# A change to a kernel

A Trainium2 kernel in raw Bass. Each change is traced through the code before it is run; then its result is given, and at the end why.

## The inputs

The reference program's inputs, by name, type and shape:

~~~text
x: float32 [6250, 256]
src: int32 [100000]
dst: int32 [100000]
edge_attr_64: float32 [100000, 64]
edge_type_6: int32 [100000]
edge_weight: float32 [100000]
node_type_3: int32 [6250]
L0_gnn_ln_g: float32 [256]
L0_gnn_ln_b: float32 [256]
L0_gnn_Wq: float32 [256, 256]
L0_gnn_bq: float32 [256]
L0_gnn_Wk: float32 [256, 256]
L0_gnn_bk: float32 [256]
L0_gnn_Wv: float32 [256, 256]
L0_gnn_bv: float32 [256]
L0_gnn_Wo: float32 [256, 256]
L0_gnn_bo: float32 [256]
L0_gnn_Wdk: float32 [256, 64]
L0_gnn_bdk: float32 [256]
L0_gnn_Wdv: float32 [256, 64]
L0_gnn_bdv: float32 [256]
L1_gnn_Wk: float32 [3, 256, 256]
L1_gnn_bk: float32 [3, 256]
L1_gnn_Wq: float32 [3, 256, 256]
L1_gnn_bq: float32 [3, 256]
L1_gnn_Wv: float32 [3, 256, 256]
L1_gnn_bv: float32 [3, 256]
L1_gnn_Wa: float32 [3, 256, 256]
L1_gnn_ba: float32 [3, 256]
L1_gnn_rel_pri: float32 [6, 4]
L1_gnn_rel_att: float32 [6, 4, 64, 64]
L1_gnn_rel_msg: float32 [6, 4, 64, 64]
L1_gnn_skip: float32 [3]
L1_gnn_ln_g: float32 [3, 256]
L1_gnn_ln_b: float32 [3, 256]
~~~

## The kernel

This version passes the check below. Parts that the changes do not touch are left out, as marked.

~~~python
from contextlib import ExitStack
import numpy as np
import concourse.bass as bass
from concourse import mybir
F32 = mybir.dt.float32
F32R = mybir.dt.float32r
BF16 = mybir.dt.bfloat16
I32 = mybir.dt.int32
ALU = mybir.AluOpType
ACT = mybir.ActivationFunctionType
AX = mybir.AxisListType.X
ds = bass.ds
P = 128
N, E, D, R = 6250, 100000, 256, 64
TYPES, RELS, HEADS = 3, 6, 4
DK = D // HEADS
HALF = D // P
EPS = 1e-5
CUTOFF = 5.0
SUB = 21
SEG = SUB * RELS
PER_GROUP = 6
GROUP = SUB * PER_GROUP
GROUPS = -(-N // GROUP)
SUBS = GROUPS * PER_GROUP
# ... lines 26 to 28 left out
PER_PART = 800
EP = P * PER_PART
REAL_PARTS = E // PER_PART
T0, T1 = 4, 3
CH0, CH1 = T0 * P, T1 * P
U = 8
BIG = 2.0 ** 100
FLOOR = -1e25
MIN_STEPS = 3
PARTS = 3
# ... lines 39 to 46 left out
    def slot(self, depth):
        return self.off % depth
    def prev(self, n=1):
        return Item(self.i, self.off - n, self.unroll)
    def count(self, lag=0, per=1, extra=0):
        if isinstance(self.i, int):
            return (self.unroll * self.i + self.off + 1 - lag) * per + extra
        return self.i * (self.unroll * per) + ((self.off + 1 - lag) * per + extra)
# ... lines 55 to 59 left out
def wait(eng, sem, item, lag=0, per=1, extra=0):
    value = item.count(lag, per, extra)
    if not (isinstance(value, int) and value <= 0):
        eng.wait_ge(sem, value)
def hold(eng, held, sem, value):
    eng.wait_ge(sem, value)
    eng.sem_inc(held, 1)
# ... lines 67 to 87 left out
def run_chunks(eng, steps, stages):
    most = max(lag for lag, _ in stages)
    for s in range(2 * U):
        for lag, f in stages:
            if s >= lag:
                f(Item(s // U, s % U - lag, U))
    with eng.Fori(2, steps) as i:
        for u in range(U):
            for lag, f in stages:
                f(Item(i, u - lag, U))
    for e in range(most):
        for lag, f in stages:
            if e < lag:
                f(Item(steps, e - lag, U))
def halves(ap):
    return ap.rearrange("(c p) n -> p c n", p=P)
def build(nc, x, rec, edge_feat_t, node_type, w0, out):
    with ExitStack() as top:
        def sem(name):
            return nc.alloc_semaphore(name=name)
        def sems(name, n):
            return [sem(f"{name}{k}") for k in range(n)]
        def keep(name, shape, dt=F32):
            return top.enter_context(nc.sbuf_tensor(name, shape, dt))
# ... lines 112 to 125 left out
        iota = keep("iota", [P, GROUP])
        eps, one, minus_big = keep("eps", [P, 1]), keep("one", [P, 1]), keep("minus_big", [P, 1])
# ... lines 128 to 132 left out
        before = nc.snapshot_sems()
# ... lines 134 to 138 left out
        c.update(w1=w1, w1_loaded=w1_loaded)
# ... lines 140 to 145 left out
def prepare(nc, c):
    sem = c["sem"]
    w0 = c["w0"]
    ROW = PER_PART // MINI
    with ExitStack() as ctx:
        def sb(name, shape, dt=F32):
            return ctx.enter_context(nc.sbuf_tensor(name, shape, dt))
        rec_in = sb("rec_in", [P, PER_PART, 4], I32)
        rec_out = sb("rec_out", [P, PER_PART, 4])
        key = sb("key", [P, PER_PART])
# ... lines 156 to 163 left out
        junk = sb("junk", [P, 2, REAL_PARTS])
# ... lines 165 to 182 left out
        zeros = sb("sort_zeros", [GROUP, GROUPS])
# ... lines 184 to 201 left out
        filled = sem("prep_filled")
# ... lines 203 to 213 left out
        with nc.Block() as block:
# ... lines 215 to 278 left out
            def _(dve):
# ... lines 280 to 321 left out
                dst, src, kind = rec_in[:, :, 1], rec_in[:, :, 0], rec_in[:, :, 2]
# ... lines 323 to 411 left out
def nodes_0(nc, c):
    sem, sems = c["sem"], c["sems"]
    w0 = c["w0"]
    UN = 4
    with ExitStack() as ctx:
        def sb(name, shape, dt=F32):
            return ctx.enter_context(nc.sbuf_tensor(name, shape, dt))
        def ps(name, shape):
            return ctx.enter_context(nc.psum_tensor(name, shape, F32))
# ... lines 421 to 454 left out
        held = sem("node0_held")
        with nc.Block() as block:
            @block.sync
            def _(sp):
# ... lines 459 to 486 left out
            def _(pool):
# ... lines 488 to 503 left out
            def _(act):
                act.wait_ge(w_loaded, 80)
                def root(a):
                    def f(it):
                        k = it.slot(4)
                        wait(act, mean_ready[a], it)
                        wait(act, shift_ready[a], it, 4)
                        act.activation(std[a][k][:], mv[a][k][:, 1:2], ACT.Sqrt,
                                       bias=c["eps"][0:GROUP, :]).then_inc(std_ready[a], 1)
                    return f
                def relu(it):
# ... lines 515 to 518 left out
                    act.activation(hs[k][:], xs[k][:], ACT.Relu, bias=shift[0][k][:],
                                   scale=rstd[0][k][:]).then_inc(h_ready, 1)
                def norm(it):
# ... lines 522 to 524 left out
                    act.activation(xn[k][:], hs[k][:], ACT.Identity, bias=shift[1][k][:],
                                   scale=rstd[1][k][:]).then_inc(xn_ready, 1)
                def affine(it):
# ... lines 528 to 530 left out
                    for j in range(HALF):
                        act.activation(xnT[k][:, j, :], xnT_p[k % 2][:, j, :], ACT.Identity, bias=beta_t[:, j:j + 1],
                                       scale=gamma_t[:, j:j + 1]).then_inc(xnT_ready, 1)
# ... lines 534 to 546 left out
            def _(dve):
# ... lines 548 to 557 left out
                    def f(it):
                        k = it.slot(4)
                        if a == 0:
                            wait_slot(dve, x_loaded, it)
                        else:
                            wait(dve, h_ready, it)
                        dve.bn_stats(stat[a][k][:], src[k][:]).then_inc(stat_ready[a], 1)
                    return f
                def moments(a):
                    def f(it):
                        k = it.slot(4)
                        wait(dve, stat_ready[a], it)
                        dve.sem_inc(held, 1)
                        wait(dve, shift_ready[a], it, 4)
                        dve.sem_inc(held, 1)
                        dve.bn_aggr(mv[a][k][:], stat[a][k][:]).then_inc(mean_ready[a], 1)
                    return f
                def inverse(a):
                    def f(it):
                        k = it.slot(4)
                        wait(dve, std_ready[a], it)
                        wait(dve, h_ready if a == 0 else xn_ready, it, 4)
                        dve.reciprocal(rstd[a][k][:], std[a][k][:]).then_inc(rstd_ready[a], 1)
                    return f
                def offset(a):
                    def f(it):
                        k = it.slot(4)
                        wait(dve, rstd_ready[a], it)
                        dve.scalar_tensor_tensor(shift[a][k][:], mv[a][k][:, 0:1], -1.0, rstd[a][k][:],
                                                 ALU.mult, ALU.mult).then_inc(shift_ready[a], 1)
# ... lines 588 to 607 left out
            def _(pe):
# ... lines 609 to 629 left out
def edges_0(nc, c):
    sem, sems = c["sem"], c["sems"]
    w0 = c["w0"]
    with ExitStack() as ctx:
        def sb(name, shape, dt=F32):
            return ctx.enter_context(nc.sbuf_tensor(name, shape, dt))
        def ps(name, shape):
            return ctx.enter_context(nc.psum_tensor(name, shape, F32))
        LAST = 96
# ... lines 639 to 642 left out
        rec = [sb(f"rec{k}", [P, T0, 4]) for k in range(U)]
        feat = [sb(f"feat{k}", [R, CH0]) for k in range(U)]
        parts = [sb(f"parts{k}", [P, CH0], F32R) for k in range(2)]
        lead = [sb(f"feat_lead{k}", [LAST + 1, CH0], F32R) for k in range(2)]
        ones = sb("edge_ones", [LAST + 1 - R, CH0])
# ... lines 648 to 650 left out
        local = [sb(f"local{k}", [P, T0]) for k in range(2)]
        hot = [sb(f"hot{k}", [P, T0, GROUP]) for k in range(4)]
        hotT = [sb(f"hotT{k}", [GROUP, T0, P], BF16) for k in range(2)]
# ... lines 654 to 661 left out
        qe_p = ps("qe_p", [P, T0, D])
        hotT_p = ps("hotT_p", [GROUP, T0, P])
        sum_p = ps("sum_p", [GROUP, 2, D])
        w_loaded, filled = sem("w_edge_loaded"), sem("edge0_filled")
# ... lines 666 to 668 left out
        local_ready, hot_ready = sem("local_ready"), sem("hot_ready")
        hotT_turned, hotT_ready = sem("hotT_turned"), sem("hotT_ready")
# ... lines 671 to 674 left out
        stored, held = sem("total_stored"), sem("edge0_held")
        LOADS = 3
        def first_of(s):
            return q_blk[s][:, PARTS * D:Q_ROW].bitcast(F32)
        with nc.Block() as block:
            @block.sync
            def _(sp):
# ... lines 682 to 685 left out
                steps = chunk_steps(sp, c["steps0"])
# ... lines 687 to 733 left out
            def _(pool):
                steps = chunk_steps(pool, c["steps0"])
                def gather(it):
# ... lines 737 to 756 left out
            def _(act):
                steps = chunk_steps(act, c["steps0"])
# ... lines 759 to 782 left out
            def _(dve):
# ... lines 784 to 799 left out
                steps = chunk_steps(dve, c["steps0"])
                def locate(it):
                    k, s = it.slot(2), it.slot(U)
                    wait_slot(dve, loaded, it, LOADS)
                    wait(dve, total_ready, it, U)
                    last = s if isinstance(it.i, int) and it.index == 0 else it.prev().slot(U)
                    dve.tensor_scalar(keep[s][:], first_of(s)[0:GROUP], first_of(last)[0:GROUP], None, ALU.is_equal)
                    wait(dve, hot_ready, it, 2)
                    dve.tensor_scalar(local[k][:], rec[s][:, :, 1], first_of(s), None,
                                      ALU.subtract).then_inc(local_ready, 1)
                def one_hot(it):
                    wait(dve, local_ready, it)
                    wait(dve, msg_summed, it, 4)
                    dve.tensor_tensor(hot[it.slot(4)][:],
                                      c["iota"][:].rearrange("p (o n) -> p o n", o=1).to_broadcast([P, T0, GROUP]),
                                      local[it.slot(2)][:].rearrange("p (t o) -> p t o", o=1).to_broadcast(
                                          [P, T0, GROUP]), ALU.is_equal).then_inc(hot_ready, 1)
                def q_times_k(it):
# ... lines 818 to 821 left out
                def scores(it):
# ... lines 823 to 838 left out
                def weights(it):
# ... lines 840 to 853 left out
            def _(pe):
                pe.wait_ge(w_ready, 1)
                steps = chunk_steps(pe, c["steps0"])
# ... lines 857 to 871 left out
                def q_of_edges(it):
# ... lines 873 to 889 left out
def nodes_1(nc, c):
    sem, sems = c["sem"], c["sems"]
    w0 = c["w0"]
    UN = 4
    KINDS = TYPES * HALF
    with ExitStack() as ctx:
        def sb(name, shape, dt=F32):
            return ctx.enter_context(nc.sbuf_tensor(name, shape, dt))
        def ps(name, shape):
            return ctx.enter_context(nc.psum_tensor(name, shape, F32))
# ... lines 900 to 902 left out
        bias = sb("b_kvq", [P, TYPES, 3 * D])
# ... lines 904 to 920 left out
        qrel = [sb(f"qrel{k}", [P, RELS * D]) for k in range(2)]
# ... lines 922 to 941 left out
        held = sem("node1_held")
        qrel_rows = c["qrel_d"].rearrange("(n r) d -> n (r d)", r=RELS)
        def rounds(eng, sem_list, it, depth, per=16):
# ... lines 945 to 949 left out
        with nc.Block() as block:
            @block.sync
            def _(sp):
# ... lines 953 to 955 left out
                def load_in(it):
                    k = it.slot(UN)
                    rows = ds(it.index * P, P)
# ... lines 959 to 961 left out
                def load_out(it):
                    k = it.slot(UN)
                    rows = ds(it.index * P, P)
# ... lines 965 to 970 left out
                def store_x(it):
                    k = it.slot(UN)
                    rows = ds(it.index * P, P)
# ... lines 974 to 983 left out
            def _(pool):
                def gather(it):
# ... lines 986 to 1013 left out
            def _(act):
# ... lines 1015 to 1033 left out
                def h_lead(it):
# ... lines 1035 to 1037 left out
                    act.copy(hT_lead[k][:], hT_p[:]).then_inc(hT_lead_ready, 1)
                def q_lead(it):
# ... lines 1040 to 1042 left out
                    act.copy(qT_lead[k][:], qT_p).then_inc(qT_lead_ready, 1)
# ... lines 1044 to 1053 left out
            def _(dve):
# ... lines 1055 to 1059 left out
                dve.tensor_tensor(w_rest[:], w_raw[:], w_lead[:], ALU.subtract).then_inc(w_ready, 1)
                dve.wait_ge(scaled, RELS * HALF)
                dve.wait_ge(w_lead_ready, 2)
                dve.tensor_tensor(a_rest[:], a_raw[:], a_lead[:], ALU.subtract).then_inc(w_ready, 1)
# ... lines 1064 to 1077 left out
                def scale(it):
# ... lines 1079 to 1085 left out
                def h_rest(it):
# ... lines 1087 to 1089 left out
                    dve.tensor_tensor(hT_rest[k][:], hT_p[:], hT_lead[k][:], ALU.subtract).then_inc(hT_split, 1)
# ... lines 1091 to 1107 left out
                def q_rest(it):
# ... lines 1109 to 1111 left out
                    dve.tensor_tensor(qT_rest[k][:], qT_p, qT_lead[k][:], ALU.subtract).then_inc(qT_split, 1)
                def rel_out(it):
# ... lines 1114 to 1116 left out
                    dve.tensor_copy(qrel[k][:, 0:2 * D], rel_p[0][:].rearrange("n r d -> n (r d)")).then_inc(rel_dve, 1)
# ... lines 1118 to 1120 left out
            def _(pe):
# ... lines 1122 to 1143 left out
                def project(it):
# ... lines 1145 to 1150 left out
                    def sum_parts(dst, cols):
                        for a in range(HALF):
                            lead, rest = hT_lead[k][:, a, :], hT_rest[k][:, a, :]
# ... lines 1154 to 1159 left out
                    sum_parts(kv_p[:], slice(0, 2 * D)).then_inc(kv_summed, 1)
                    wait(pe, qT_split, it, 1)
                    sum_parts(q_p[:, 0, :], slice(2 * D, 3 * D)).then_inc(q_summed, 1)
# ... lines 1163 to 1167 left out
                def relate(it):
# ... lines 1169 to 1172 left out
                    for pair in range(PAIRS):
                        rels = slice(2 * pair, 2 * pair + 2)
# ... lines 1175 to 1177 left out
                            pe.matmul(dst, qT_lead[k][:, a, :], a_rest[:, a, rels, :], start=False, stop=False)
                            ins = pe.matmul(dst, qT_rest[k][:, a, :], a_lead[:, a, rels, :], start=False, stop=True)
                    ins.then_inc(rel_summed, 1)
                run_stages(pe, BATCHES, ((6, turn_q), (2, out_project), (4, turn_h), (5, project), (1, turn_agg),
                                         (7, relate)), UN)
def edges_1(nc, c):
    sem, sems = c["sem"], c["sems"]
    w0 = c["w0"]
    with ExitStack() as ctx:
        def sb(name, shape, dt=F32):
# ... lines 1188 to 1211 stand in the diff
        drop = [sb(f"drop{k}", [SEG, HEADS]) for k in range(U)]
        fade = [sb(f"fade{k}", [SEG, HEADS]) for k in range(U)]
        diff = [sb(f"diff{k}", [P, T1, HEADS]) for k in range(2)]
        capped = [sb(f"capped{k}", [P, T1, HEADS]) for k in range(2)]
        wv = [sb(f"wv{k}", [P, T1, HEADS, DK + 1]) for k in range(2)]
# ... lines 1217 to 1229 stand in the diff
        top_ready, old_ready, peak_ready, drop_ready = sem("top_ready"), sem("old_ready"), sem("peak_ready"), sem("drop_ready")
        of_edge_ready, diff_ready, capped_ready = sem("peak_of_edge"), sem("diff_ready"), sem("capped_ready")
# ... lines 1232 to 1242 stand in the diff
                used = [sp.alloc_register(f"used1{k}") for k in range(U)]
                sp.reg_mov(blk, 0)
                sp.reg_mov(k_in, 0)
                def load(it):
                    k = it.slot(U)
                    b = sp.snap(blk, min_val=0, max_val=SUBS)
                    sp.reg_load((first, n), c["runs1"][0:1, ds(b, 1), :])
                    sp.reg_mul(at, k_in, CH1 // MINI)
                    sp.reg_add(at, at, first)
                    sp.reg_mul(at, at, MINI)
                    edge = sp.snap(at, min_val=0, max_val=EP - CH1)
                    sp.reg_alu(row, blk, SUBS - 1, ALU.min)
                    sub = sp.snap(row, min_val=0, max_val=SUBS - 1)
# ... lines 1256 to 1261 left out
                    sp.dma_start(qrel[k][:], c["qrel_d"][ds(sub * SEG, SEG), :]).then_inc(loaded[k], 16)
                    sp.dma_start(key[k][:], c["key_d"][:, ds(edge, CH1)].to_broadcast([SEG, CH1])
                                 ).then_inc(loaded[k], 16)
                    sp.dma_start(par[k][:], w0["par1"][ds(flag * P, P), ds(sub * 3, 3)]).then_inc(loaded[k], 16)
# ... lines 1266 to 1269 left out
                    sp.reg_alu(blk, blk, SUBS, ALU.min)
                    sp.reg_alu(done, 1, done, ALU.subtract)
                    sp.reg_mul(k_in, k_in, done)
                def store(it):
                    k = it.slot(U)
                    b = sp.snap(used[k], min_val=0, max_val=SUBS)
                    wait(sp, acc_ready, it)
                    sp.sem_inc(held, 1)
                    wait(sp, stored, it, 1, per=16)
                    sp.sem_inc(held, 1)
                    sp.dma_start(c["acc_d"][ds(b * SEG, SEG), :], acc[k][:].rearrange("s h e -> s (h e)")
                                 ).then_inc(stored, 16)
                run_chunks(sp, steps, ((0, load), (6, store)))
                sp.wait_ge(stored, Item(steps, -1, U).count(per=16))
# ... lines 1284 to 1299 stand in the diff
                    pool.sem_inc(held, 1)
                    wait(pool, wv_ready, it, U)
                    pool.sem_inc(held, 1)
                    for t in range(T1):
                        pool.indirect_dma_start(
                            kv[k][:, t, :], None, c["kv1_d"],
                            bass.IndirectOffsetOnAxis(ap=rec[k][:, t, 0:1].bitcast(I32), axis=0)
                        ).then_inc(gathered[k], 16)
                def fade_acc(it):
                    s, last = it.slot(U), it.prev().slot(U)
                    hold(pool, held, fade_ready, it.count())
                    wait(pool, acc_ready, it, 1)
# ... lines 1312 to 1348 stand in the diff
                        for h in range(HEADS):
# ... lines 1350 to 1374 stand in the diff
                    wait_slot(dve, gathered, it, T1)
                    wait(dve, score_ready, it, 2)
                    dve.tensor_tensor(qk[k][:].rearrange("p t h e -> p t (h e)"), qe_p[:, 0:T1, :], kv[s][:, :, 0:D],
                                      ALU.mult).then_inc(qk_ready, 1)
                def scores(it):
# ... lines 1380 to 1429 stand in the diff
                    wait(dve, top_ready, it, per=HEADS)
                    wait(dve, of_edge_ready, it, U)
                    dve.scalar_tensor_tensor(peak[s][:], top[s][:], FLOOR, old[s][:], ALU.max,
                                             ALU.max).then_inc(peak_ready, 1)
                def peak_drop(it):
                    s = it.slot(U)
                    wait(dve, peak_ready, it)
                    wait(dve, fade_ready, it, U)
                    dve.tensor_tensor(drop[s][:], old[s][:], peak[s][:], ALU.subtract).then_inc(drop_ready, 1)
                def below_peak(it):
                    wait(dve, of_edge_ready, it)
                    wait(dve, capped_ready, it, 2)
                    dve.tensor_tensor(diff[it.slot(2)][:], score[it.slot(4)][:], peak_p[:],
                                      ALU.subtract).then_inc(diff_ready, 1)
# ... lines 1444 to 1488 stand in the diff
                    k = it.slot(4)
# ... lines 1490 to 1496 stand in the diff
                    k, s = it.slot(2), it.slot(U)
                    wait(pe, wv_ready, it)
                    wait(pe, hot_ready, it)
                    wait(pe, acc_ready, it, 1)
                    for t in range(T1):
# ... lines 1502 to 1508 stand in the diff
    w0 = c["w0"]
    UN = 4
    KINDS = TYPES * HALF
    ROW = HEADS * (DK + 1)
    with ExitStack() as ctx:
        def sb(name, shape, dt=F32):
            return ctx.enter_context(nc.sbuf_tensor(name, shape, dt))
        def ps(name, shape):
            return ctx.enter_context(nc.psum_tensor(name, shape, F32))
# ... lines 1518 to 1533 left out
        count = [sb(f"count{k}", [P, 1]) for k in range(UN)]
# ... lines 1535 to 1565 left out
        stored, held = sems("out_stored", UN), sem("out_held")
# ... lines 1567 to 1576 left out
        with nc.Block() as block:
            @block.sync
            def _(sp):
                for dst, src in ((m_rel[:], w0["m_rel"]), (w_raw[:], w0["w_a"].rearrange("(a p) n -> p a n", p=P)),
# ... lines 1581 to 1583 left out
                    sp.dma_start(dst, src).then_inc(w_loaded, 16)
                def load_in(it):
                    k = it.slot(UN)
                    rows = ds(it.index * P, P)
                    rounds(sp, gathered, it)
                    sp.sem_inc(held, 1)
                    sp.dma_start(who_in[k][:], c["who_d"][rows, :]).then_inc(who_in_loaded[k], 16)
                def load_x(it):
                    k = it.slot(UN)
                    rows = ds(it.index * P, P)
                    wait(sp, under_ready, it, UN)
                    sp.sem_inc(held, 1)
                    sp.dma_start(x1h1[k][:], c["x1h1_d"][rows, :]).then_inc(x_loaded[k], 16)
                def load_out(it):
                    k = it.slot(UN)
                    rows = ds(it.index * P, P)
                    rounds(sp, stored, it)
                    sp.sem_inc(held, 1)
                    sp.dma_start(who_out[k][:], c["who_d"][rows, :]).then_inc(who_out_loaded[k], 16)
# ... lines 1603 to 1606 left out
            def _(pool):
                kind = pool.alloc_register("kind_pool")
                pool.wait_ge(w_ready, 2)
                def gather(it):
# ... lines 1611 to 1644 left out
            def _(act):
                act.wait_ge(w_loaded, 16 * WEIGHTS)
                act.activation(gain[:], skip[:], ACT.Sigmoid).then_inc(gain_ready, 1)
                def mean_out(it):
                    k = it.slot(2)
                    wait(act, tT_summed, it, 2)
                    for pair in range(PAIRS):
                        act.wait_ge(meanT_turned, it.count(1, PAIRS, pair + 1))
                        act.copy(meanT[k][:, 2 * pair:2 * pair + 2], meanT_p[pair][:]).then_inc(meanT_ready, 1)
# ... lines 1654 to 1663 left out
                def norm(it):
# ... lines 1665 to 1667 left out
                    act.activation(normed[k][:], mixed[k][:], ACT.Identity, bias=shift[k][:],
                                   scale=rstd_here[k][:]).then_inc(normed_ready, 1)
                run_stages(act, BATCHES, ((2, mean_out), (5, norm), (3, sum_out), (4, root)), UN)
            @block.vector
            def _(dve):
# ... lines 1673 to 1691 left out
                def inverses(it):
# ... lines 1693 to 1698 left out
                    dve.tensor_reduce(count[s][:], here[k][:], AX, ALU.add).then_inc(count_ready, 1)
                def means(it):
# ... lines 1701 to 1703 left out
                    wait(dve, meanT_turned, it, 2, per=PAIRS)
                    dve.tensor_tensor(mean[k][:].rearrange("n r (h e) -> n (r h) e", e=DK), of_heads(s)[:, :, 0:DK],
                                      inv[k][:].rearrange("n (m o) -> n m o", o=1).to_broadcast(
                                          [P, RELS * HEADS, DK]), ALU.mult).then_inc(mean_ready, 1)
                def at_least_one(it):
# ... lines 1709 to 1712 left out
                    dve.tensor_scalar(most[k][:], count[k][:], 1.0, None, ALU.max).then_inc(most_ready, 1)
# ... lines 1714 to 1717 left out
                    dve.tensor_scalar(absent[k][:], count[k][:], 0.5, None, ALU.is_lt).then_inc(present_ready, 1)
# ... lines 1719 to 1772 left out
                def scale(it):
# ... lines 1774 to 1793 left out
            def _(pe):
# ... lines 1795 to 1797 left out
                def turn(it):
                    k = it.slot(2)
                    wait(pe, mean_ready, it)
                    for pair in range(PAIRS):
                        if not (isinstance(it.i, int) and it.index == 0):
                            pe.wait_ge(meanT_ready, it.count(2, PAIRS, pair + 1))
# ... lines 1804 to 1808 left out
                def relate(it):
                    k = it.slot(2)
                    wait(pe, meanT_ready, it, per=PAIRS)
# ... lines 1812 to 1827 left out
def device_arrays(a):
    def f(name):
        return np.ascontiguousarray(a[name])
    def padded(v, n, fill=0):
        out = np.full((n,) + v.shape[1:], fill, v.dtype)
        out[:v.shape[0]] = v
        return out
    rec = np.empty((EP, 4), np.int32)
    rec[:, 0] = padded(f("src").astype(np.int32, copy=False), EP)
    rec[:, 1] = padded(f("dst").astype(np.int32, copy=False), EP, RELS * N)
    rec[:, 2] = padded(f("edge_type_6").astype(np.int32, copy=False), EP)
    rec[:, 3] = padded(f("edge_weight"), EP).view(np.int32)
    a_rel, m_rel = np.zeros((P, HALF, RELS, P), np.float32), np.zeros((P, RELS, HALF, P), np.float32)
    prior = np.empty((P, HALF, RELS), np.float32)
    for h in range(HEADS):
        rows = slice(h % 2 * DK, h % 2 * DK + DK)
        for r in range(RELS):
            a_rel[rows, h // 2, r, rows] = f("L1_gnn_rel_att")[r, h].T
# ... lines 1846 to 1852 stand in the diff
    for h in range(HEADS):
        spread_head[:, h, h, :] = 1.0
    return {
        "x": padded(f("x"), NP),
        "rec": rec,
        "edge_feat_t": np.ascontiguousarray(padded(f("edge_attr_64"), EP).T),
        "node_type": padded(f("node_type_3").astype(np.int32, copy=False), NP)[None, :],
        "w_qkv": np.concatenate([f("L0_gnn_Wq").T, f("L0_gnn_Wk").T, f("L0_gnn_Wv").T], 1),
        "b_qkv": np.concatenate([f("L0_gnn_bq"), f("L0_gnn_bk"), f("L0_gnn_bv")])[None, :],
        "b_o": f("L0_gnn_bo")[None, :],
        "gamma_t": np.ascontiguousarray(f("L0_gnn_ln_g").reshape(HALF, P).T),
        "beta_t": np.ascontiguousarray(f("L0_gnn_ln_b").reshape(HALF, P).T),
        "w_edge": np.concatenate([f("L0_gnn_Wdk").T, f("L0_gnn_Wdv").T], 1),
        "b_edge": np.concatenate([f("L0_gnn_bdk"), f("L0_gnn_bdv")])[None, :],
# ... lines 1867 to 1900 left out
~~~

## The check

Each version is built for the chip and then run in the instruction-level simulator with its race detector on. The run must end, and the outputs must be finite and agree with the reference within bounds. A version can fail by a data race, a semaphore race, a deadlock, NaN or inf, wrong values, a read of memory that it has not written, or a refusal by the build. The simulator fills memory that was never written with NaN and refuses most reads of bytes that still belong to an earlier tile.

## Change 1, to the kernel above

~~~diff
--- before.py
+++ after.py
@@ -1188,24 +1188,26 @@
             return ctx.enter_context(nc.sbuf_tensor(name, shape, dt))
         def ps(name, shape, dt=F32):
             return ctx.enter_context(nc.psum_tensor(name, shape, dt))
-        spread_head = sb("spread_head", [HEADS * PARTS, HEADS, SEG], BF16)
+        LANE = 32
+        spread_head = sb("spread_head", [T1 * LANE, HEADS, SEG], BF16)
+        zeros = sb("edge1_zeros", [P, T1, HEADS])
         identity = sb("ident_bf16", [P, P], BF16)
+        WARM = 6
+        ones = sb("warm_ones", [P, D], BF16)
         rec = [sb(f"rec1{k}", [P, T1, 4]) for k in range(U)]
         key = [sb(f"key{k}", [SEG, CH1]) for k in range(U)]
         qrel = [sb(f"qrel1{k}", [SEG, D]) for k in range(U)]
         par = [sb(f"par1{k}", [P, 3]) for k in range(U)]
         kv = [sb(f"kv1c{k}", [P, T1, 2 * D]) for k in range(U)]
-        dist = [sb(f"dist{k}", [SEG, CH1]) for k in range(2)]
-        mask = [sb(f"mask{k}", [SEG, CH1]) for k in range(4)]
-        local = [sb(f"local1{k}", [P, T1]) for k in range(2)]
+        far = [sb(f"far{k}", [SEG, T1, P]) for k in range(4)]
         hot = [sb(f"hot1{k}", [P, T1, SEG]) for k in range(U)]
-        hotT = [sb(f"hotT1{k}", [SEG, CH1]) for k in range(4)]
+        hotT = [sb(f"hotT1{k}", [SEG, T1, P]) for k in range(4)]
         qk = [sb(f"qk1{k}", [P, T1, HEADS, DK]) for k in range(2)]
         score = [sb(f"score{k}", [P, T1, HEADS]) for k in range(4)]
-        rest = [[sb(f"score_rest{k}{j}", [P, T1, HEADS]) for j in range(PARTS - 1)] for k in range(2)]
-        parts = [sb(f"score_parts{k}", [P, T1, PARTS, HEADS], BF16) for k in range(2)]
-        partsT = [sb(f"score_partsT{k}", [PARTS * HEADS, CH1], BF16) for k in range(2)]
-        junk = [sb(f"masked_scores{k}", [SEG, HEADS, CH1]) for k in range(2)]
+        rest = [sb(f"score_rest{k}", [P, T1, HEADS]) for k in range(2)]
+        parts = [sb(f"score_parts{k}", [P, T1, LANE], BF16) for k in range(2)]
+        partsT = [sb(f"score_partsT{k}", [T1 * LANE, P], BF16) for k in range(2)]
+        junk = [sb(f"masked_scores{k}", [SEG, HEADS, T1, P]) for k in range(2)]
         top = [sb(f"top{k}", [SEG, HEADS]) for k in range(U)]
         old = [sb(f"old{k}", [SEG, HEADS]) for k in range(U)]
         peak = [sb(f"peak{k}", [SEG, HEADS]) for k in range(U)]
@@ -1217,13 +1219,14 @@
         faded = [sb(f"faded{k}", [SEG, HEADS, DK + 1]) for k in range(2)]
         acc = [sb(f"acc{k}", [SEG, HEADS, DK + 1]) for k in range(U)]
         qe_p = ps("qe1_p", [P, 4, D])
-        score_p = ps("score_p", [SEG, HEADS, CH1])
-        partsT_p = ps("partsT_p", [PARTS * HEADS, CH1], BF16)
+        score_p = ps("score_p", [SEG, T1, HEADS, P])
+        turn_p = ps("turn_p", [P, 4 * D], BF16)
+        partsT_p, warm_p = turn_p[0:T1 * LANE, 0:P], turn_p[:, 2 * D:4 * D].bitcast(F32)
         peak_p = ps("peak_p", [P, T1, HEADS])
         sum_p = ps("sum1_p", [SEG, HEADS, DK + 1])
         const_loaded, filled = sem("edge1_consts"), sem("edge1_filled")
         loaded, gathered = sems("edge1_loaded", U), sems("kv1_gathered", U)
-        dist_ready, mask_ready, local_ready, hot_ready, hotT_ready = sem("dist1"), sem("mask1"), sem("local1"), sem("hot1"), sem("hotT1")
+        far_ready, hot_ready, hotT_ready = sem("far1"), sem("hot1"), sem("hotT1")
         qe_ready, qk_ready, score_ready = sem("qe1"), sem("qk1"), sem("score1")
         split_ready = sem("score_split")
         partsT_turned, partsT_ready, spread_ready = sem("partsT_turned"), sem("partsT_ready"), sem("score_spread")
@@ -1232,11 +1235,13 @@
         weight_ready, fade_ready, wv_ready = sem("weight1"), sem("fade_ready"), sem("wv_ready")
         summed, faded_ready, acc_ready = sem("wv_summed"), sem("faded_ready"), sem("acc_ready")
         stored, held = sem("acc_stored"), sem("edge1_held")
-        LOADS = 4
+        LOADS, FILLS = 4, U + 5
         with nc.Block() as block:
             @block.sync
             def _(sp):
-                sp.dma_start(spread_head[:], w0["spread_head"]).then_inc(const_loaded, 16)
+                for t in range(T1):
+                    sp.dma_start(spread_head[t * LANE:t * LANE + PARTS * HEADS, :, :],
+                                 w0["spread_head"]).then_inc(const_loaded, 16)
                 steps = chunk_steps(sp, c["steps1"])
                 blk, k_in, first, n, at, row, later, done = (sp.alloc_register(name + "1") for name in (
                     "blk", "k_in", "first", "n", "at", "row", "later", "done"))
@@ -1284,16 +1289,8 @@
                 sp.sem_inc(held, 1)
             @block.gpsimd
             def _(pool):
-                pool.wait_ge(filled, U + 1)
+                pool.wait_ge(filled, FILLS)
                 steps = chunk_steps(pool, c["steps1"])
-                def one_hot(it):
-                    hold(pool, held, local_ready, it.count())
-                    wait(pool, summed, it, U)
-                    pool.sem_inc(held, 1)
-                    for t in range(T1):
-                        ins = pool.tensor_scalar(hot[it.slot(U)][:, t, :], c["iota"][:],
-                                                 local[it.slot(2)][:, t:t + 1], None, ALU.is_equal)
-                    ins.then_inc(hot_ready, 1)
                 def gather(it):
                     k = it.slot(U)
                     wait_slot(pool, loaded, it, LOADS)
@@ -1312,37 +1309,45 @@
                     pool.sem_inc(held, 1)
                     pool.tensor_tensor(faded[it.slot(2)][:], acc[last][:], fade[s][:].rearrange(
                         "s (h o) -> s h o", o=1).to_broadcast([SEG, HEADS, DK + 1]), ALU.mult).then_inc(faded_ready, 1)
-                run_chunks(pool, steps, ((5, fade_acc), (1, one_hot), (0, gather)))
+                def part(k, j):
+                    return parts[k][:, :, j * HEADS:(j + 1) * HEADS]
+                def split_scores(it):
+                    k, n = it.slot(2), it.slot(4)
+                    hold(pool, held, score_ready, it.count())
+                    wait(pool, partsT_turned, it, 2)
+                    pool.sem_inc(held, 1)
+                    pool.tensor_copy(part(k, 0), score[n][:]).then_inc(split_ready, 1)
+                    pool.wait_ge(split_ready, it.count(1, 4, 1))
+                    pool.sem_inc(held, 1)
+                    pool.tensor_tensor(rest[k][:], score[n][:], part(k, 0), ALU.subtract).then_inc(split_ready, 1)
+                    hold(pool, held, split_ready, it.count(1, 4, 2))
+                    pool.tensor_copy(part(k, 1), rest[k][:]).then_inc(split_ready, 1)
+                    pool.wait_ge(split_ready, it.count(1, 4, 3))
+                    pool.sem_inc(held, 1)
+                    pool.tensor_tensor(part(k, 2), rest[k][:], part(k, 1), ALU.subtract).then_inc(split_ready, 1)
+                run_chunks(pool, steps, ((5, fade_acc), (2, split_scores), (0, gather)))
             @block.scalar
             def _(act):
                 steps = chunk_steps(act, c["steps1"])
                 def distances(it):
-                    s = it.slot(U)
+                    s, k = it.slot(U), it.slot(4)
                     wait_slot(act, loaded, it, LOADS)
-                    wait(act, hotT_ready, it, 2)
-                    act.activation(dist[it.slot(2)][:].rearrange("s (t p) -> s t p", p=P),
-                                   key[s][:].rearrange("s (p t) -> s t p", t=T1), ACT.Abs,
-                                   bias=par[s][0:SEG, 0:1]).then_inc(dist_ready, 1)
+                    wait(act, top_ready, it, 4, per=HEADS)
+                    act.activation(far[k][:], key[s][:].rearrange("s (p t) -> s t p", t=T1), ACT.Abs,
+                                   bias=par[s][0:SEG, 0:1], scale=BIG).then_inc(far_ready, 1)
                 def transposed_hot(it):
-                    wait(act, dist_ready, it)
+                    k = it.slot(4)
+                    wait(act, far_ready, it)
                     wait(act, of_edge_ready, it, 4)
-                    wait(act, mask_ready, it, 4)
-                    act.activation(hotT[it.slot(4)][:], dist[it.slot(2)][:], ACT.Relu, bias=c["one"][0:SEG, :],
-                                   scale=-1.0).then_inc(hotT_ready, 1)
-                def masks(it):
-                    k = it.slot(4)
-                    wait(act, hotT_ready, it)
-                    wait(act, top_ready, it, 4, per=HEADS)
-                    act.activation(mask[k][:], hotT[k][:], ACT.Identity, bias=c["minus_big"][0:SEG, :],
-                                   scale=BIG).then_inc(mask_ready, 1)
+                    act.activation(hotT[k][:], far[k][:], ACT.Relu, bias=c["one"][0:SEG, :],
+                                   scale=-1.0 / BIG).then_inc(hotT_ready, 1)
                 def weights(it):
-                    k, s = it.slot(2), it.slot(U)
+                    k = it.slot(2)
                     wait(act, capped_ready, it)
                     wait(act, summed, it, 2)
                     act.activation(wv[k][:, :, :, DK], capped[k][:], ACT.Exp).then_inc(weight_ready, 1)
-                    wait(act, drop_ready, it)
-                    wait(act, faded_ready, it, U)
-                    act.activation(fade[s][:], drop[s][:], ACT.Exp).then_inc(fade_ready, 1)
+                def weigh(it):
+                    k, s = it.slot(2), it.slot(U)
                     wait(act, weight_ready, it)
                     wait_slot(act, gathered, it, T1)
                     for t in range(T1):
@@ -1350,25 +1355,37 @@
                             ins = act.activation(wv[k][:, t, h, 0:DK], kv[s][:, t, D + h * DK:D + (h + 1) * DK],
                                                  ACT.Copy, scale=wv[k][:, t, h, DK:DK + 1])
                     ins.then_inc(wv_ready, 1)
+                def fades(it):
+                    s = it.slot(U)
+                    wait(act, drop_ready, it)
+                    wait(act, faded_ready, it, U)
+                    act.activation(fade[s][:], drop[s][:], ACT.Exp).then_inc(fade_ready, 1)
                 def partsT_out(it):
                     wait(act, partsT_turned, it)
                     wait(act, spread_ready, it, 2)
-                    act.copy(partsT[it.slot(2)][:], partsT_p[:]).then_inc(partsT_ready, 1)
-                run_chunks(act, steps, ((1, transposed_hot), (2, masks), (0, distances), (4, weights), (2, partsT_out)))
+                    act.copy(partsT[it.slot(2)][:], partsT_p).then_inc(partsT_ready, 1)
+                run_chunks(act, steps, ((4, weights), (4, weigh), (2, partsT_out), (0, distances), (0, transposed_hot),
+                                        (4, fades)))
             @block.vector
             def _(dve):
                 for k in range(U):
                     dve.memset(peak[k][:], 0.0)
                     dve.memset(acc[k][:], 0.0).then_inc(filled, 1)
+                dve.memset(zeros[:], 0.0).then_inc(filled, 1)
+                for k in range(2):
+                    dve.memset(parts[k][:], 0.0).then_inc(filled, 1)
+                dve.memset(ones[:], 1.0).then_inc(filled, 1)
                 dve.tensor_copy(identity[:], c["ident"][:]).then_inc(filled, 1)
-                dve.wait_ge(filled, U + 1)
+                dve.wait_ge(filled, FILLS)
                 steps = chunk_steps(dve, c["steps1"])
-                def locate(it):
+                def one_hot(it):
                     s = it.slot(U)
                     wait_slot(dve, loaded, it, LOADS)
-                    wait(dve, hot_ready, it, 2)
-                    dve.tensor_scalar(local[it.slot(2)][:], rec[s][:, :, 2], par[s][:, 1:2], None,
-                                      ALU.subtract).then_inc(local_ready, 1)
+                    wait(dve, summed, it, U)
+                    dve.scalar_tensor_tensor(hot[s][:],
+                                             c["iota"][:].rearrange("p (o n) -> p o n", o=1).to_broadcast([P, T1, SEG]),
+                                             par[s][:, 1:2], rec[s][:, :, 2:3].to_broadcast([P, T1, SEG]),
+                                             ALU.add, ALU.is_equal).then_inc(hot_ready, 1)
                 def q_times_k(it):
                     k, s = it.slot(2), it.slot(U)
                     wait(dve, qe_ready, it)
@@ -1380,50 +1397,25 @@
                     wait(dve, qk_ready, it)
                     wait(dve, diff_ready, it, 4)
                     dve.tensor_reduce(score[it.slot(4)][:], qk[it.slot(2)][:], AX, ALU.add).then_inc(score_ready, 1)
-                def lead_part(j):
-                    def f(it):
-                        k = it.slot(2)
-                        if j == 0:
-                            wait(dve, score_ready, it)
-                            wait(dve, partsT_turned, it, 2)
-                        else:
-                            dve.wait_ge(split_ready, it.count(1, 4, 2 * j))
-                        src = score[it.slot(4)] if j == 0 else rest[k][j - 1]
-                        dve.tensor_copy(parts[k][:, :, j, :], src[:]).then_inc(split_ready, 1)
-                    return f
-                def rest_part(j):
-                    def f(it):
-                        k = it.slot(2)
-                        dve.wait_ge(split_ready, it.count(1, 4, 2 * j + 1))
-                        src = score[it.slot(4)] if j == 0 else rest[k][j - 1]
-                        if j == 0:
-                            dve.tensor_tensor(rest[k][0][:], src[:], parts[k][:, :, j, :],
-                                              ALU.subtract).then_inc(split_ready, 1)
-                        else:
-                            dve.tensor_tensor(parts[k][:, :, j + 1, :], src[:], parts[k][:, :, j, :],
-                                              ALU.subtract).then_inc(split_ready, 1)
-                    return f
-                def maxima(h):
-                    def f(it):
-                        k, s = it.slot(2), it.slot(U)
-                        if h == 0:
-                            wait(dve, spread_ready, it)
-                            dve.sem_inc(held, 1)
-                            wait(dve, mask_ready, it)
-                            dve.sem_inc(held, 1)
-                            wait(dve, top_ready, it, 2, per=HEADS)
-                            dve.sem_inc(held, 1)
-                            wait(dve, peak_ready, it, U)
-                            dve.sem_inc(held, 1)
-                        dve.tensor_tensor_reduce(junk[k][:, h, :], score_p[:, h, :], mask[it.slot(4)][:], 1.0, -BIG,
-                                                 ALU.add, ALU.max, top[s][:, h:h + 1]).then_inc(top_ready, 1)
-                    return f
+                def maxima(it):
+                    k, s = it.slot(2), it.slot(U)
+                    wait(dve, spread_ready, it)
+                    dve.sem_inc(held, 1)
+                    wait(dve, far_ready, it)
+                    dve.sem_inc(held, 1)
+                    wait(dve, top_ready, it, 2, per=HEADS)
+                    dve.sem_inc(held, 1)
+                    wait(dve, peak_ready, it, U)
+                    dve.sem_inc(held, 1)
+                    for h in range(HEADS):
+                        dve.tensor_tensor_reduce(junk[k][:, h], score_p[:, :, h, :], far[it.slot(4)][:], 1.0, -BIG,
+                                                 ALU.subtract, ALU.max, top[s][:, h:h + 1]).then_inc(top_ready, 1)
                 def old_peak(it):
                     s = it.slot(U)
                     wait(dve, drop_ready, it, U)
                     wait(dve, peak_ready, it, 1)
-                    dve.tensor_scalar(old[s][:], peak[it.prev().slot(U)][:], par[s][0:SEG, 2:3], None,
-                                      ALU.add).then_inc(old_ready, 1)
+                    dve.tensor_tensor(old[s][:], peak[it.prev().slot(U)][:],
+                                      par[s][0:SEG, 2:3].to_broadcast([SEG, HEADS]), ALU.add).then_inc(old_ready, 1)
                 def new_peak(it):
                     s = it.slot(U)
                     wait(dve, old_ready, it)
@@ -1444,45 +1436,45 @@
                 def cap(it):
                     wait(dve, diff_ready, it)
                     wait(dve, weight_ready, it, 2)
-                    dve.tensor_scalar(capped[it.slot(2)][:], diff[it.slot(2)][:], 0.0, None,
+                    dve.tensor_tensor(capped[it.slot(2)][:], diff[it.slot(2)][:], zeros[:],
                                       ALU.min).then_inc(capped_ready, 1)
                 def add_acc(it):
                     wait(dve, summed, it)
                     wait(dve, faded_ready, it)
                     wait(dve, stored, it, U, per=16)
                     dve.tensor_tensor(acc[it.slot(U)][:], faded[it.slot(2)][:], sum_p[:], ALU.add).then_inc(acc_ready, 1)
-                run_chunks(dve, steps, ((2, q_times_k), (4, below_peak), (2, scores), (4, cap), (0, locate),
-                                        (3, maxima(0)), (2, lead_part(0)), (3, maxima(1)), (2, rest_part(0)),
-                                        (3, maxima(2)), (2, lead_part(1)), (3, maxima(3)), (2, rest_part(1)),
-                                        (3, old_peak), (5, add_acc), (3, new_peak), (3, peak_drop)))
+                run_chunks(dve, steps, ((2, q_times_k), (3, old_peak), (4, below_peak), (2, scores), (4, cap),
+                                        (3, maxima), (5, add_acc), (3, new_peak), (0, one_hot), (3, peak_drop)))
             @block.tensor
             def _(pe):
-                pe.wait_ge(const_loaded, 16)
-                pe.wait_ge(filled, U + 1)
+                pe.wait_ge(const_loaded, 16 * T1)
+                pe.wait_ge(filled, FILLS)
                 steps = chunk_steps(pe, c["steps1"])
                 def q_of_edges(it):
                     k, s = it.slot(4), it.slot(U)
                     wait(pe, hotT_ready, it)
                     wait(pe, qk_ready, it, 1)
                     for t in range(T1):
-                        ins = pe.matmul(qe_p[:, t, :], hotT[k][:, t * P:(t + 1) * P], qrel[s][:], start=True, stop=True)
+                        ins = pe.matmul(qe_p[:, t, :], hotT[k][:, t, :], qrel[s][:], start=True, stop=True)
                     ins.then_inc(qe_ready, 1)
+                def keep_warm(it):
+                    wait(pe, partsT_ready, it, 1)
+                    for _ in range(WARM):
+                        pe.matmul(warm_p, identity[:], ones[:], start=True, stop=True)
                 def turn_parts(it):
                     k = it.slot(2)
                     wait(pe, split_ready, it, per=4)
                     wait(pe, partsT_ready, it, 1)
-                    for t in range(T1):
-                        ins = pe.transpose(partsT_p[:, t * P:(t + 1) * P],
-                                           parts[k][:, t].rearrange("p j h -> p (j h)"), identity[:])
-                    ins.then_inc(partsT_turned, 1)
+                    pe.transpose(partsT_p, parts[k][:].rearrange("p t c -> p (t c)"),
+                                 identity[:]).then_inc(partsT_turned, 1)
                 def spread(it):
                     k = it.slot(2)
                     wait(pe, partsT_ready, it)
                     wait(pe, top_ready, it, 1, per=HEADS)
                     for h in range(HEADS):
                         for t in range(T1):
-                            cols = slice(t * P, (t + 1) * P)
-                            ins = pe.matmul(score_p[:, h, cols], spread_head[:, h, :], partsT[k][:, cols],
+                            rows = slice(t * LANE, t * LANE + PARTS * HEADS)
+                            ins = pe.matmul(score_p[:, t, h, :], spread_head[rows, h, :], partsT[k][rows, :],
                                             start=True, stop=True)
                     ins.then_inc(spread_ready, 1)
                 def peaks_of_edges(it):
@@ -1490,7 +1482,7 @@
                     wait(pe, peak_ready, it)
                     wait(pe, diff_ready, it, 1)
                     for t in range(T1):
-                        ins = pe.matmul(peak_p[:, t, :], hotT[k][:, t * P:(t + 1) * P], peak[it.slot(U)][:],
+                        ins = pe.matmul(peak_p[:, t, :], hotT[k][:, t, :], peak[it.slot(U)][:],
                                         start=True, stop=True)
                     ins.then_inc(of_edge_ready, 1)
                 def sum_values(it):
@@ -1502,7 +1494,7 @@
                         ins = pe.matmul(sum_p[:], hot[s][:, t, :], wv[k][:, t].rearrange("p h e -> p (h e)"),
                                         start=t == 0, stop=t == T1 - 1)
                     ins.then_inc(summed, 1)
-                run_chunks(pe, steps, ((5, sum_values), (1, q_of_edges), (2, turn_parts), (3, peaks_of_edges),
+                run_chunks(pe, steps, ((5, sum_values), (1, q_of_edges), (2, keep_warm), (2, turn_parts), (3, peaks_of_edges),
                                        (2, spread)))
 def nodes_out(nc, c):
     sem, sems = c["sem"], c["sems"]
@@ -1846,7 +1838,7 @@
             m_rel[rows, r, h // 2, rows] = f("L1_gnn_rel_msg")[r, h]
             prior[rows, h // 2, r] = f("L1_gnn_rel_pri")[r, h]
     par1 = np.zeros((2, P, SUBS, 3), np.float32)
-    par1[:, :, :, 0] = -(np.arange(P)[:, None] + SEG * np.arange(SUBS))
+    par1[:, :, :, 0] = -BIG * (np.arange(P)[:, None] + SEG * np.arange(SUBS))
     par1[:, :, :, 1] = SEG * np.arange(SUBS)
     par1[0, :, :, 2] = -BIG
     spread_head = np.zeros((PARTS, HEADS, HEADS, SEG), np.float32)
~~~

### Trace

1. Hunks in order.
   - Buffers: `spread_head` becomes [96, 4, 126]. `zeros` and `ones` are new. `dist`, `mask` and `local` go and `far` comes. `hotT`, `rest`, `parts`, `partsT` and `junk` are reshaped.
   - PSUM: `score_p` becomes [126, 3, 4, 128], and `turn_p` holds both `partsT_p` and `warm_p`.
   - Semaphores: `far_ready` replaces `dist_ready`, `mask_ready` and `local_ready`; `FILLS` is U + 5.
   - SP: three loads of `spread_head`.
   - Pool: `one_hot` goes, `split_scores` comes.
   - ACT: `masks` goes, `distances` is scaled by BIG, and `weights` splits into `weights`, `weigh` and `fades`.
   - DVE: extra memsets, `one_hot`, one `maxima`, `tensor_tensor` forms, a new stage order.
   - PE: `keep_warm`, a single transpose, row-sliced `spread`.
   - Host: column 0 of `par1` is scaled by BIG.

2. PSUM space. `qe_p` is 4·256·4 = 4096 bytes, 2 banks. `score_p` is 3·4·128·4 = 6144 bytes, 3 banks. `turn_p` is 1024·2 = 2048 bytes, 1 bank. `peak_p` and `sum_p` (1040 bytes) take 1 each. The sum is 8, and the old list also took 8. SBUF loses `mask` and `dist` (9216 bytes), and gains `far` (6144), `ones` (512) and a little in `parts`, so it shrinks.

3. Fill counts. The DVE increments `filled` 8 times for `acc`, once for `zeros`, twice for `parts`, once for `ones` and once for `identity`: 13 = `FILLS`. Pool, DVE and PE all wait for 13, so Pool's writes into `parts` follow the memsets and PE's read of `ones` follows its memset. `const_loaded` receives 3·16 = 48, and PE waits for `16 * T1` = 48, a full total that no partial arrival can meet.

4. Can `spread` read unwritten rows? For t = 1, `rows` is 32 to 43. The DMA wrote exactly those rows of `spread_head`. `partsT` has all 96 rows, because the transpose takes `parts[k]` as [128, 96], whose columns 12 to 31 of each lane are zeroed. Column t·32 + j·4 + h becomes partition t·32 + j·4 + h, matching the order (part, head) of the constant. Starts 0, 32 and 64 are legal row positions.

5. Do the row tiles share a bank? The Trainium skill's TensorE page says matmuls from distinct row groups run concurrently, and its PSUM page forbids different row tiles in one bank at once. `score_p[:, t, h, :]` puts all four heads of t into 4·128·4 = 2048 bytes, so row tile t owns bank t of the three. Adjacent matmuls with different t go to different banks.

6. Does `warm_p` collide with ACT's read of `partsT_p` in the same bank? `keep_warm(it)` starts with `wait(pe, partsT_ready, it, 1)`. For item 0 the wait vanishes and nothing reads the bank. For item 5 it requires 5, meaning copies 0 to 4 are done. ACT's copy 5 waits for `partsT_turned` ≥ 6, set by a transpose issued after the six warm matmuls; PSUM writes land in issue order. The byte ranges are 0–255 and 1024–2047. Clearing the written bits harms nothing, since no group accumulates there.

7. Split on Pool. For item i the waits are 4i+1, 4i+2 and 4i+3, from `count(1, 4, n)`. Each follows the producing operation, which covers the skill's warning about consecutive Pool instructions. Could the first increment of item i+1 satisfy PE's wait for 4(i+1) in place of the fourth of item i? Each Q7 core takes instructions in order and completion needs all eight, so the earlier finishes no later than the later. `parts[k]` is reused after `partsT_turned` of i−2. `rest[k]` was last read before that transpose. All operands are SBUF, which Pool may access.

8. `score` slot reuse: DVE waits for `diff_ready` with lag 4. `diff` follows `of_edge_ready`, `peak_ready`, `top_ready`, `spread_ready`, the transpose, then all four split operations. Pool's reads are inside that chain.

9. `far[it % 4]`: readers are `transposed_hot` and `maxima`. `distances(it)` waits for `top_ready` of it−4 times 4. That maximum follows `spread`, `score`, `qe_ready` and so `hotT_ready` of it−4, which covers both readers. `hotT` is released by `of_edge_ready` lag 4, and `q_of_edges` precedes that on PE. The old mask wait has no reader left to protect.

10. Values. `far` = |BIG·key − BIG·segment|; BIG is 2^100 and keys and segments stay below 2^18, so products are exact and below 2^118, below overflow. An equal pair gives exactly 0. `hotT` = Relu(1 − |d|). `score_p − far` is the score itself for a match and at most about −BIG otherwise; the seed −BIG gives the old floor. `FLOOR` then caps `peak` as before. `one_hot` tests iota + SEG·sub == key, integers below 2^24, so it is the same truth as before. iota has GROUP = 126 = SEG columns.

11. Reused inputs: the waits of `load` before `rec` are in lines left out, unchanged. The moved readers, `one_hot` and `distances`, still lie upstream of `hot_ready`, `qe_ready` and `acc_ready`. `weigh` waits for `weight_ready` and `gathered`; `weights` waits for `summed` lag 2 before overwriting `wv`. `fades` keeps its two waits.

12. Deadlock at step s. DVE begins `q_times_k(s−2)`, whose `qe` came at PE step s−1. `maxima(s−3)` needs `spread(s−3)`, last at PE step s−1, which needs Pool's split and ACT's copy of step s−1. ACT's `weights(s−5)` ahead of that copy needs `cap(s−5)`, issued on DVE in step s−1 before `maxima`. `add_acc(s−5)` needs `sum_values(s−5)`, first on PE at step s, and `fade_acc(s−5)`, first on Pool, fed by `fades(s−5)` of ACT step s−1. `peaks_of_edges(s−3)` waits for `new_peak(s−3)`, which needs nothing later from PE. `spread(s−2)` waits for `maxima(s−3)`, already issued. `transposed_hot(s)` needs item s−4 from PE step s−1. No cycle. At steps 0 to 5 absent lags only remove waits; the tail runs the same order.

13. Operand shapes: `maxima` uses three [126, 3, 128] operands with one PSUM input. `old_peak` broadcasts [126, 1] to 4 columns. Both are legal for the DVE.

14. Forecast: no fault follows from the printed lines. The riskiest new access is the warm matmul beside `partsT_p`, closed by `wait(pe, partsT_ready, it, 1)`. What remains is the unprinted load wait and the builder's view of the new operand forms.

Verdict before the run: it passes the check (chance of passing: 83 in 100).

### Result

The version passed the check. It also gave the right result on a Trainium2 chip.

## Why change 1 passed

A near version failed with a data race:

~~~text
PsumBankConflict: PSUM bank conflict (core 0): DVE READ(qe1_p) and the earlier PE WRITE(qe1_p) both use PSUM bank 1, partitions 0-31, and nothing orders them: the earlier instruction is PE instruction #8399 and engine DVE is only synchronized with PE instructions through #8393.
Prior Instruction I-14476 :  PE Matmult out=[dt.float32@qe1_p_set+768:[[1024, 128], [1, 256]]] in=[dt.bfloat16@warm_ones_set:[[256, 128], [1, 256]], dt.bfloat16@ident_bf16_set:[[128, 128], [1, 128]]] start_tensor_calc=True stop_tensor_calc=True tile_size=(128, 128) tile_position=(0, 0) 
[cut]
~~~

From that version to this one:

~~~diff
--- before.py
+++ after.py
@@ -1221,5 +1221,6 @@
         qe_p = ps("qe1_p", [P, 4, D])
         score_p = ps("score_p", [SEG, T1, HEADS, P])
-        partsT_p = ps("partsT_p", [T1 * LANE, P], BF16)
+        turn_p = ps("turn_p", [P, 4 * D], BF16)
+        partsT_p, warm_p = turn_p[0:T1 * LANE, 0:P], turn_p[:, 2 * D:4 * D].bitcast(F32)
         peak_p = ps("peak_p", [P, T1, HEADS])
         sum_p = ps("sum1_p", [SEG, HEADS, DK + 1])
@@ -1363,5 +1364,5 @@
                     wait(act, partsT_turned, it)
                     wait(act, spread_ready, it, 2)
-                    act.copy(partsT[it.slot(2)][:], partsT_p[:]).then_inc(partsT_ready, 1)
+                    act.copy(partsT[it.slot(2)][:], partsT_p).then_inc(partsT_ready, 1)
                 run_chunks(act, steps, ((4, weights), (4, weigh), (2, partsT_out), (0, distances), (0, transposed_hot),
                                         (4, fades)))
@@ -1458,11 +1459,12 @@
                     ins.then_inc(qe_ready, 1)
                 def keep_warm(it):
+                    wait(pe, partsT_ready, it, 1)
                     for _ in range(WARM):
-                        pe.matmul(qe_p[:, T1, :], identity[:], ones[:], start=True, stop=True)
+                        pe.matmul(warm_p, identity[:], ones[:], start=True, stop=True)
                 def turn_parts(it):
                     k = it.slot(2)
                     wait(pe, split_ready, it, per=4)
                     wait(pe, partsT_ready, it, 1)
-                    pe.transpose(partsT_p[:], parts[k][:].rearrange("p t c -> p (t c)"),
+                    pe.transpose(partsT_p, parts[k][:].rearrange("p t c -> p (t c)"),
                                  identity[:]).then_inc(partsT_turned, 1)
                 def spread(it):
@@ -1493,5 +1495,5 @@
                                         start=t == 0, stop=t == T1 - 1)
                     ins.then_inc(summed, 1)
-                run_chunks(pe, steps, ((5, sum_values), (1, q_of_edges), (0, keep_warm), (2, turn_parts), (3, peaks_of_edges),
+                run_chunks(pe, steps, ((5, sum_values), (1, q_of_edges), (2, keep_warm), (2, turn_parts), (3, peaks_of_edges),
                                        (2, spread)))
 def nodes_out(nc, c):
~~~

The riskiest access is `warm_p`. The six matmuls of `keep_warm` write bytes 1024 to 2047 of the one bank whose bytes 0 to 255 ACT reads as `partsT_p`. `wait(pe, partsT_ready, it, 1)` keeps it right: before item i's warm matmuls, ACT has finished copies 0 to i−1. Copy i waits for `partsT_turned`, raised by a transpose issued after them; the PSUM skill page has PE writes landing in issue order.

In the near version the target was `qe_p[:, T1, :]`, element offset 768, byte 3072, in bank 1 of `qe1_p`. `qe_p[:, 2, :]`, which `q_times_k` reads on DVE, starts at byte 2048 of `qe1_p`, the first byte of that bank. `keep_warm` had no wait and followed `q_of_edges`, whose last matmul raises `qe_ready`. The message has DVE synchronized through #8393 and the conflicting matmul at #8399, six later, which equals `WARM`; #8393 is likely the last matmul of `q_of_edges`.

The rule, in the message and on the PSUM page, is that two engines may not touch one bank and quadrant unordered, even in disjoint columns. The change moves the target to `turn_p`, adds the wait, and moves the stage from 0 to 2. At stage 0 that wait would need a copy whose transpose stands later on PE (not run).

The trace in hindsight. The forecast was right. Step 6 decided it: it tested the shared bank of `warm_p` and `partsT_p` against the wait and the later transpose, with the right byte ranges.

One false wording, without effect on the verdict: step 10's "`FLOOR` then caps `peak` as before". `new_peak` applies `ALU.max` with `FLOOR`, so −1e25 is a lower bound.

The bank sum of 8, the 13 fills, the load total of 48 and the stage order of step 12 recount correctly. Step 4 rested partly on the left-out layout of `w0["spread_head"]`, step 10 on the left-out filling of `key_d`, step 11 on the left-out waits of `load`. The pass settles these for the run and the builder's view in step 14; the chip gave the right result too.

To carry over. When filler matmuls are added to keep PE busy, find every other engine that reads or writes any column of their PSUM bank, then check that a wait precedes the filler and that the next such access waits on the last filler matmul or on a matmul or transpose that PE issues after it.
